# A change to a kernel

A Trainium2 kernel in Tile for eight cores. Each change is traced through the code before it is run; then its result is given, and at the end why.

## The inputs

From the reference program:

~~~python
kernel_name = 'mk_cond_resid_d2_seqx_r4_c43050'
~~~

The reference program's inputs, by name, type and shape, before any split over the cores:

~~~text
x: bfloat16 [64, 64, 256]
cond_1024: bfloat16 [64, 256]
L0_cond_W_q: bfloat16 [256, 256]
L0_cond_b_q: bfloat16 [256]
L0_cond_W_kv: bfloat16 [256, 512]
L0_cond_b_kv: bfloat16 [512]
L0_cond_no_op_k: bfloat16 [1, 16, 1, 16]
L0_cond_no_op_v: bfloat16 [1, 16, 1, 16]
L0_cond_W_proj: bfloat16 [256, 256]
L0_cond_b_proj: bfloat16 [256]
L1_cond_W_z: bfloat16 [256, 256]
L1_cond_U_z: bfloat16 [256, 256]
L1_cond_C_z: bfloat16 [256, 256]
L1_cond_b_z: bfloat16 [256]
L1_cond_W_r: bfloat16 [256, 256]
L1_cond_U_r: bfloat16 [256, 256]
L1_cond_C_r: bfloat16 [256, 256]
L1_cond_b_r: bfloat16 [256]
L1_cond_W: bfloat16 [256, 256]
L1_cond_U: bfloat16 [256, 256]
L1_cond_C: bfloat16 [256, 256]
L1_cond_b: bfloat16 [256]
~~~

## The kernel

This version passes the check below.

~~~python
import ml_dtypes
import numpy as np
from concourse import mybir
BF = mybir.dt.bfloat16
F32 = mybir.dt.float32
ALU = mybir.AluOpType
ACTF = mybir.ActivationFunctionType
ET = mybir.EngineType
T = 64
NB = 8
CH = 16
NCH = T // CH
BIG = -1.0e30
SHIPS = [(0, 16), (16, 32), (32, 48), (48, 56), (56, 60), (60, 63), (63, 64)]
SEM_OF = [0, 0, 0, 1, 2, 3, 4]
SUBS = [(0, 8), (8, 16), (16, 32), (32, 48), (48, 64)]
BEGINS = [2, 7, 16, 32]
def input_shard_spec():
    eight = ("core_a", "core_b", "hbm")
    return {"x": (eight, None, None), "cond_1024": (eight, None)}
def constants():
    p = np.arange(128)[:, None]
    b = np.arange(8)[None, :]
    head = (p // 16 == b).astype(float)
    one = (p == b).astype(float)
    big = np.where((p < NB) & (p != b), BIG, 0.0)
    sv = (p == 1) * 1.0 - (p == 2)
    neg = (p == 0) * -1.0
    v0 = (p == 2) * 1.0
    pad = np.zeros((128, 5))
    return np.concatenate([head, one, big, sv, neg, v0, pad], 1).astype(ml_dtypes.bfloat16)
def kernel(tc, ins, outs):
    nc = tc.nc
    with (
        tc.sbuf_pool(name="w", bufs=1) as wp,
        tc.psum_pool(name="ps", bufs=1) as pp,
    ):
        body(tc, nc, ins, outs[0], wp, pp)
def body(tc, nc, ins, out, wp, pp):
    act, dve, pe, pool, sp = nc.scalar, nc.vector, nc.tensor, nc.gpsimd, nc.sync
    def sb(name, shape, dt=BF):
        return wp.tile(shape, dt, name=name, tag=name)
    def bank(name):
        return pp.tile([128, 512], F32, name=name, tag=name)
    RB = [bank(f"rb{m}") for m in range(2)]
    HB = [bank(f"hb{m}") for m in range(2)]
    ZB = [bank(f"zb{i}") for i in range(2)]
    actp, scr = bank("actp"), bank("scr")
    cst_d = nc.inline_tensor(constants(), name="gru_constants")
    cst = sb("cst", [128, 32])
    hmask, one8, am8 = cst[:, 0:8], cst[:, 8:16], cst[:, 16:24]
    c_sv, c_neg, c_v0, c_e0 = cst[:, 24:25], cst[:, 25:26], cst[:, 26:27], cst[:, 8:9]
    ones, ident = sb("ones", [128, 128]), sb("ident", [128, 128])
    amask = sb("amask", [128, NB, 16])
    condp = sb("condp", [128, 256])
    condT = sb("condT", [128, 2, NB])
    xrow = [sb(f"xrow{c}", [128, 256]) for c in range(NCH)]
    wk, wv = sb("wk", [128, 2, 256]), sb("wv", [128, 2, 256])
    wq, wpj = sb("wq", [128, 2, 256]), sb("wpj", [128, 2, 256])
    W = {g: sb(f"W{g}", [128, 2, 256]) for g in "zrh"}
    C = {g: sb(f"C{g}", [128, 2, 256]) for g in "zrh"}
    U = {g: sb(f"U{g}", [128, 2, 256]) for g in "zrh"}
    ra, rk, rq, rp = (sb(n, [128, 256]) for n in ("ra", "rk", "rq", "rp"))
    rg = {g: sb(f"rg{g}", [128, 256]) for g in "zrh"}
    v0c = sb("v0c", [128, 2])
    bqc, cvec = sb("bqc", [128, 2], F32), sb("cvec", [128, 2], F32)
    vT = {g: sb(f"vT{g}", [128, 2, NB]) for g in "zrh"}
    bd = [[sb(f"bd{s}{m}", [128, NB, 16]) for m in range(2)] for s in range(2)]
    xT = [sb(f"xT{c}", [128, 2, 128]) for c in range(NCH)]
    qT = [sb(f"qT{c}", [128, 2, 128]) for c in range(NCH)]
    wm = [sb(f"wm{c}", [128, 128]) for c in range(NCH)]
    x1T = [sb(f"x1T{c}", [128, 2, 128]) for c in range(NCH)]
    P = [sb(f"P{m}", [128, 128]) for m in range(2)]
    k2 = lambda ap: ap.rearrange("(k p) n -> p k n", p=128)
    row = lambda ap: ap.unsqueeze(0)
    hw = lambda ap: ap.rearrange("a h b d -> (a h b d)")
    flat = lambda t: t[:].rearrange("p b h -> p (b h)")
    tb = lambda ap: ap.rearrange("p (t b) -> p t b", b=NB)
    names = {"z": "_z", "r": "_r", "h": ""}
    def loadx(eng, c):
        eng.dma_start(out=xrow[c][:, :],
                      in_=ins["x"][:, c * CH:(c + 1) * CH, :].rearrange("b t d -> t b d"))
    def mm(o, l, r, start=False):
        pe.matmul(o, l, r, start=start, stop=False, skip_group_check=True)
    def half(w, k, m):
        return w[:, k, m * 128:(m + 1) * 128]
    def rhalf(r, m):
        return r[:, m * 128:(m + 1) * 128]
    def steps(col, n):
        return col.unsqueeze(1).to_broadcast([128, n, NB])
    region = tc.manual_schedule(engines={ET.PE, ET.Activation, ET.DVE, ET.SP, ET.Pool})
    region.__enter__()
    dve.memset(ra[:], 0.0)
    dve.memset(condp[:], 0.0)
    dve.memset(rq[:], 0.0)
    act.preload_act_table(ACTF.Sigmoid)
    sp.dma_start(out=wv[:], in_=k2(ins["L0_cond_W_kv"][:, 256:512]))
    act.dma_start(out=cst[:], in_=cst_d[:, :])
    sp.dma_start(out=condp[0:NB, :], in_=ins["cond_1024"][:, :])
    sp.dma_start(out=wq[:], in_=k2(ins["L0_cond_W_q"]))
    sp.dma_start(out=rq[0:1, :], in_=row(ins["L0_cond_b_q"][:]))
    sp.dma_start(out=wk[:], in_=k2(ins["L0_cond_W_kv"][:, 0:256]))
    sp.dma_start(out=wpj[:], in_=k2(ins["L0_cond_W_proj"]))
    for g in "zhr":
        sp.dma_start(out=C[g][:], in_=k2(ins["L1_cond_C" + names[g]]))
        sp.dma_start(out=W[g][:], in_=k2(ins["L1_cond_W" + names[g]]))
    for g in "rhz":
        sp.dma_start(out=U[g][:], in_=k2(ins["L1_cond_U" + names[g]]))
    for c in range(1, NCH):
        loadx(sp, c)
    dve.memset(rk[:], 0.0)
    dve.memset(ones[:], 1.0)
    for s in (1, 0):
        for m in range(2):
            dve.memset(bd[s][m][:], 0.0)
    dve.memset(rp[:], 0.0)
    for g in "zhr":
        dve.memset(rg[g][:], 0.0)
    loadx(pool, 0)
    pool.dma_start(out=ra[0:2, :], in_=ins["L0_cond_b_kv"][:].rearrange("(a n) -> a n", a=2))
    pool.dma_start(out=ra[2:3, :], in_=row(hw(ins["L0_cond_no_op_v"])))
    pool.dma_start(out=rk[0:1, :], in_=row(hw(ins["L0_cond_no_op_k"])))
    pool.affine_select(ident[:], ones[:], [[-1, 128]], ALU.is_equal, 0.0, base=0, channel_multiplier=1)
    pool.dma_start(out=rp[0:1, :], in_=row(ins["L0_cond_b_proj"][:]))
    for g in "zhr":
        pool.dma_start(out=rg[g][0:1, :], in_=row(ins["L1_cond_b" + names[g]][:]))
    act.copy(amask[:], am8.unsqueeze(2).to_broadcast([128, NB, 16]))
    N0 = SUBS[0][1] * NB
    lo, hi = slice(0, N0), slice(N0, 128)
    T0 = SUBS[0][1]
    km = lambda ap: ap.rearrange("p (m b) -> p m b", m=2)
    def kv(s, o):
        for m in range(2):
            for k in range(2):
                mm(o[:, m, :], half((wk, wv)[s], k, m), condT[:, k, :], start=(m == 0 and k == 0))
            extra = ((ra, c_e0), (rk, c_neg)) if s == 0 else ((ra, c_sv),)
            for r, col in extra:
                mm(o[:, m, :], rhalf(r, m), col.to_broadcast([128, NB]))
    def block_diag(s, o):
        for m in range(2):
            dve.tensor_tensor(bd[s][m][:, :, 8 * m:8 * m + 8],
                              o[:, m].unsqueeze(2).to_broadcast([128, NB, 8]),
                              hmask.unsqueeze(1).to_broadcast([128, NB, 8]), ALU.mult)
    def cond_part(g, o):
        for m in range(2):
            for k in range(2):
                mm(o[:, m, :], half(C[g], k, m), condT[:, k, :], start=(m == 0 and k == 0))
            mm(o[:, m, :], rhalf(rg[g], m), c_e0.to_broadcast([128, NB]))
    def proj_out(g, m, c):
        t0, t1 = SUBS[c]
        if g == "z":
            v = ZB[t0 // 32][:].rearrange("p (t m b) -> p t m b", m=2, b=NB)
            return v[:, t0 % 32:t0 % 32 + t1 - t0, m, :]
        return tb((RB if g == "r" else HB)[m][:, t0 * NB:t1 * NB])
    def cols(c):
        t0, t1 = SUBS[c]
        return t0 // CH, slice((t0 % CH) * NB, (t0 % CH + t1 - t0) * NB)
    def direct_c(g):
        for m in range(2):
            o = proj_out(g, m, 0)
            for k in range(2):
                mm(o, half(C[g], k, m), steps(condT[:, k, :], T0), start=(k == 0 and not (g == "z" and m)))
    def direct_b(g):
        for m in range(2):
            mm(proj_out(g, m, 0), rhalf(rg[g], m), steps(c_e0.to_broadcast([128, NB]), T0))
    ctp = km(scr[:, 0:16])
    for k in range(2):
        mm(ctp[:, k, :], rhalf(condp, k), one8, start=(k == 0))
    dve.tensor_copy(condT[:], ctp)
    xtp = actp[:, 0:128].bitcast(BF).rearrange("p (k n) -> p k n", k=2)
    for k in range(2):
        pe.transpose(xtp[:, k, :], rhalf(xrow[0], k), ident[:])
    act.copy(xT[0][:, :, lo], xtp[:, :, lo])
    act.copy(xT[0][:, :, hi], xtp[:, :, hi])
    kvp = [km(RB[1][:, 0:16]), km(RB[0][:, 0:16])]
    kv(1, kvp[1])
    block_diag(1, kvp[1])
    qb = [ZB[0][:, 0:N0], ZB[1][:, 0:N0]]
    for m in range(2):
        for k in range(2):
            mm(qb[m], half(wq, k, m), xT[0][:, k, lo], start=(k == 0))
        mm(qb[m], rhalf(rq, m), c_e0.to_broadcast([128, N0]))
    act.copy(qT[0][:, 0, lo], qb[0])
    dve.tensor_copy(qT[0][:, 1, lo], qb[1])
    kv(0, kvp[0])
    block_diag(0, kvp[0])
    for m in range(2):
        mm(scr[:, 16 + m:17 + m], rhalf(ra, m), c_v0)
    dve.tensor_copy(v0c[:], scr[:, 16:18])
    Pp = [HB[m][:, 0:128] for m in range(2)]
    for m in range(2):
        for k in range(2):
            mm(Pp[m], flat(bd[1][k]), half(wpj, k, m), start=(k == 0))
    act.copy(P[0][:], Pp[0])
    dve.tensor_copy(P[1][:], Pp[1])
    dps = scr[:, 64:64 + N0]
    mm(tb(dps), flat(amask), steps(one8, T0), start=True)
    for k in range(2):
        mm(dps, flat(bd[0][k]), qT[0][:, k, lo])
    act.activation(wm[0][:, lo], dps, ACTF.Sigmoid)
    cp = RB[0][:, 32:34]
    for m in range(2):
        for k in range(2):
            mm(cp[:, m:m + 1], half(wpj, k, m), v0c[:, k:k + 1])
        mm(cp[:, m:m + 1], rhalf(rp, m), c_e0)
    dve.tensor_copy(cvec[:], cp)
    direct_c("z")
    ob = [RB[1][:, 128:128 + N0], ZB[1][:, 128:128 + N0]]
    mm(ob[1], ident[:], xT[0][:, 1, lo], start=True)
    mm(ob[0], P[0][:], wm[0][:, lo], start=True)
    mm(ob[1], P[1][:], wm[0][:, lo])
    dve.scalar_tensor_tensor(x1T[0][:, 0, lo], ob[0], cvec[:, 0:1], xT[0][:, 0, lo],
                             ALU.add, ALU.add)
    act.activation(x1T[0][:, 1, lo], ob[1], ACTF.Identity, bias=cvec[:, 1:2])
    def proj_v(g, m, c, start=False):
        mm(proj_out(g, m, c), ident[:], steps(vT[g][:, m, :], SUBS[c][1] - SUBS[c][0]), start=start)
    def proj_w(g, m, c, ks=(0, 1), start=False):
        i, cs = cols(c)
        for k in ks:
            mm(proj_out(g, m, c), half(W[g], k, m), tb(x1T[i][:, k, cs]), start=start and k == 0)
    direct_b("z")
    direct_c("h")
    direct_b("h")
    for g in "zh":
        for m in range(2):
            proj_w(g, m, 0)
    direct_c("r")
    def sub_tasks(c):
        ci, cs = cols(c)
        n = cs.stop - cs.start
        nt = n // NB
        def area(m):
            return scr[:, 128 * m:128 * m + n]
        pt = scr[:, 0:128].bitcast(BF).rearrange("p (k n) -> p k n", k=2)
        def T_pe():
            for k in range(2):
                pe.transpose(pt[:, k, :], rhalf(xrow[ci], k), ident[:])
        def T_dve():
            dve.tensor_copy(xT[ci][:], pt)
        def q_pe():
            for m in range(2):
                for k in range(2):
                    mm(area(m), half(wq, k, m), xT[ci][:, k, cs], start=(k == 0 and m == 0))
        def q_act():
            for m in range(2):
                act.activation(qT[ci][:, m, cs], area(m), ACTF.Identity, bias=bqc[:, m:m + 1])
        def d_pe():
            mm(tb(area(0)), flat(amask), steps(one8, nt), start=True)
            for k in range(2):
                mm(area(0), flat(bd[0][k]), qT[ci][:, k, cs])
        def d_act():
            act.activation(wm[ci][:, cs], area(0), ACTF.Sigmoid)
        def o_pe():
            mm(area(0), P[0][:], wm[ci][:, cs], start=True)
            mm(area(1), P[1][:], wm[ci][:, cs])
            mm(area(1), ident[:], xT[ci][:, 1, cs])
        def o_dve():
            dve.scalar_tensor_tensor(x1T[ci][:, 0, cs], area(0), cvec[:, 0:1], xT[ci][:, 0, cs],
                                     ALU.add, ALU.add)
        def o_act():
            act.activation(x1T[ci][:, 1, cs], area(1), ACTF.Identity, bias=cvec[:, 1:2])
        def v_pe(g):
            def f():
                for m in range(2):
                    proj_v(g, m, c, start=(g == "z" and m == 0 and SUBS[c][0] == 32))
            return f
        def w_pe(g, *ms, v=False):
            def f():
                for m in ms:
                    if v:
                        proj_v(g, m, c)
                    proj_w(g, m, c)
            return f
        tasks = [(q_pe, None, q_act, v_pe("z")), (d_pe, None, d_act, v_pe("r")), (o_pe, o_dve, o_act, None)]
        if n <= 64:
            return tasks + [(w_pe("h", 0, 1, v=True), None, None, w_pe("z", 0, 1)),
                            (None, None, None, w_pe("r", 0, 1))]
        return [(T_pe, T_dve, None, None)] + tasks + [
            (w_pe("h", 0, v=True), None, None, w_pe("z", 0)),
            (w_pe("h", 1, v=True), None, None, w_pe("z", 1)),
            (None, None, None, w_pe("r", 0)), (None, None, None, w_pe("r", 1))]
    def cond_tasks():
        vp = {g: km(scr[:, 16 * i:16 * i + 16]) for i, g in enumerate("zhr")}
        bqp = scr[:, 64:66]
        def zh_pe():
            for g in "zh":
                cond_part(g, vp[g])
        def zh_dve():
            for g in "zh":
                dve.tensor_copy(vT[g][:], vp[g])
        def r_all():
            cond_part("r", vp["r"])
            for m in range(2):
                mm(bqp[:, m:m + 1], rhalf(rq, m), c_e0)
            act.copy(vT["r"][:], vp["r"])
            act.copy(bqc[:], bqp)
        return [(zh_pe, zh_dve, None, r_all)]
    hT = sb("hT", [128, T, 16], F32)
    last = len(SHIPS) - 1
    yT = sb("yT", [128, 2, T * NB])
    ship_of = [next(i for i, (a, b) in enumerate(SHIPS) if a <= t < b) for t in range(T)]
    yrow = [sb(f"yrow{i}", [128, 256]) for i in range(last + 1)]
    small = [b - a <= 4 for a, b in SHIPS]
    every = [sb(f"every{i}", [8, 8, b - a, 256] if small[i] else [64, b - a, 256])[:]
             for i, (a, b) in enumerate(SHIPS)]
    zt = [sb(f"zt{i}", [128, 16], F32) for i in range(2)]
    bt = [sb(f"bt{i}", [128, 16]) for i in range(2)]
    at = [sb(f"at{i}", [128, 16]) for i in range(2)]
    rh = [sb(f"rh{i}", [128, 16]) for i in range(2)]
    rs, hs = sb("rs", [128, 8], F32), sb("hs", [128, 8], F32)
    ya, yb = sb("ya", [128, 2, 128]), sb("yb", [128, 2, 128])
    for y in (yT, ya, yb):
        pool.memset(y[:], 0.0)
    ract = [actp[:, 0:8], rs[:]]
    hact = [actp[:, 8:16], hs[:]]
    def zv(t):
        return ZB[t // 32][:, (t % 32) * 16:(t % 32 + 1) * 16]
    def rv(B, t, m):
        return B[m][:, t * 8:(t + 1) * 8]
    H2 = [slice(0, 8), slice(8, 16)]
    yp = [RB[m][:, 0:128] for m in range(2)]
    def rec(g, t, v, ks=(0, 1)):
        for k in ks:
            for m in range(2):
                o = zv(t)[:, H2[m]] if g == "z" else rv(RB if g == "r" else HB, t, m)
                mm(o, half(U[g], k, m), v[:, H2[k]])
    def ycols(t):
        a, b = SHIPS[ship_of[t]]
        cols = slice(a * NB, b * NB)
        tile = yT[:, :, cols]
        if ship_of[t] == last:
            tile = (yb if t == T - 1 else ya)[:, :, 128 - (b - a) * NB:128]
        return tile.rearrange("p m (b t) -> p m b t", b=NB)[:, :, :, t - a]
    def y_task(i):
        a, b = SHIPS[i]
        pt = scr[:, 0:128].bitcast(BF).rearrange("p (m n) -> p m n", m=2)
        w0 = b * NB - 128
        rows = slice((a * NB - w0) // 32 * 32, 128)
        def f():
            for m in range(2):
                pe.transpose(pt[:, m, :], yT[:, m, w0:w0 + 128], ident[:])
        def g():
            act.copy(yrow[i][rows, :].rearrange("p (m n) -> p m n", m=2), pt[rows])
        return (f, None, g, None)
    with tc.collective(replica_groups=[list(range(8))], shared_outs=every,
                       sems=SEM_OF[-1] + 1) as cc:
        def ship(i):
            a, b = SHIPS[i]
            n = b - a
            src = yrow[i][128 - n * NB:128, :]
            to = "b R" if small[i] else "(R b)"
            sem = SEM_OF[i]
            incs.setdefault(sem, []).append((i, cc.remote_dma_broadcast_einops(
                every[i], src, remote_sem=cc.sems[sem],
                repeat=f"R (b t) f -> S {to} t f", sizes={"b": NB})))
            if SEM_OF[i:i + 2] == [sem, sem]:
                return
            got = [j for j, _ in incs[sem]]
            cc.wait_inc(cc.sems[sem], sum(inc for _, inc in incs[sem]), acquire=[every[j] for j in got])
            for j in got:
                t0, t1 = SHIPS[j]
                if small[j]:
                    sp.dma_start(out=out[:, t0:t1, :].rearrange("(r b) t d -> b r (t d)", b=NB),
                                 in_=every[j].rearrange("b r t d -> b r (t d)"))
                    continue
                cuts = [t0, t0 + 6, t0 + 11, t1] if t1 - t0 == 16 else [t0, t1]
                for u0, u1 in zip(cuts, cuts[1:]):
                    sp.dma_start(out=out[:, u0:u1, :], in_=every[j][:, u0 - t0:u1 - t0, :])
        incs = {}
        bg, pending = [], []
        for t in range(T):
            i, j = t % 2, (t + 1) % 2
            if t == 1:
                bg = cond_tasks()
            for c, begin in enumerate(BEGINS, 1):
                if t == begin:
                    bg = bg + sub_tasks(c)
            for s, (a, b) in enumerate(SHIPS[:-1]):
                if t == min(b + 1, T - 1):
                    f, _, g, _ = y_task(s)
                    bg = [(None, None, None, lambda: (f(), g())) if t == b else (f, None, g, None)] + bg
                    pending.append(s)
            task = bg.pop(0) if bg else (None,) * 4
            hp = hT[:, t - 1, :] if t else None
            if t:
                rec("r", t, bt[j], (0,))
                rec("r", t, bt[j], (1,))
                for m in range(2):
                    act.activation(ract[m], rv(RB, t, m), ACTF.Sigmoid)
                rec("z", t, bt[j])
            act.activation(zt[i][:], zv(t), ACTF.Sigmoid)
            if task[0]:
                task[0]()
            if t:
                for m in range(2):
                    dve.tensor_tensor(rh[i][:, H2[m]], ract[m], hp[:, H2[m]], ALU.mult)
                dve.scalar_tensor_tensor(at[i][:], zt[i][:], 1.0, hp, ALU.subtract, ALU.mult,
                                         reverse0=True)
            if task[1]:
                task[1]()
            if t:
                rec("h", t, rh[i], (0,))
                rec("h", t, rh[i], (1,))
            for m in range(2):
                act.activation(hact[m], rv(HB, t, m), ACTF.Tanh)
            if task[2]:
                task[2]()
            if t == 0:
                for m in range(2):
                    proj_w("r", m, 0)
                direct_b("r")
            if t and t + 1 < T:
                rec("r", t + 1, at[i])
                rec("z", t + 1, at[i])
            if task[3]:
                task[3]()
            c, s = divmod(t, CH)
            x1 = x1T[c][:, :, s * NB:(s + 1) * NB]
            v2 = lambda ap: ap.rearrange("p (m b) -> p m b", m=2)
            if t == T - 1:
                ya_last = ya[:, :, 128 - (T - SHIPS[-1][0]) * NB:128].rearrange(
                    "p m (b t) -> p m b t", b=NB)[:, :, :, T - 1 - SHIPS[-1][0]]
                dve.tensor_tensor(ya_last, v2(at[i][:]), x1, ALU.add)
                for m in range(2):
                    mm(yp[m], ya[:, m, :], ident[:], start=True)
            for m in range(2):
                dve.tensor_tensor(ycols(t)[:, m] if t == T - 1 else bt[i][:, H2[m]],
                                  hact[m], zt[i][:, H2[m]], ALU.mult)
            if t < T - 1:
                if t:
                    dve.tensor_tensor(hT[:, t, :], bt[i][:], at[i][:], ALU.add)
                else:
                    dve.tensor_copy(hT[:, t, :], bt[i][:])
                pool.tensor_tensor(ycols(t), v2(hT[:, t, :]), x1, ALU.add)
            for s in pending:
                ship(s)
            pending.clear()
        assert not bg
        for m in range(2):
            mm(yp[m], yb[:, m, :], ident[:])
        for m, copy in enumerate((dve.tensor_copy, act.copy)):
            copy(yrow[last][96:128, m * 128:(m + 1) * 128], yp[m][96:128, :])
        ship(last)
    region.__exit__(None, None, None)
~~~

## The check

Each version is built for the chip and then run in the instruction-level simulator with its race detector on. The run must end, and the outputs must be finite and agree with the reference within bounds. A version can fail by a data race, a semaphore race, a deadlock, NaN or inf, wrong values, a read of memory that it has not written, or a refusal by the build. The simulator fills memory that was never written with NaN and refuses most reads of bytes that still belong to an earlier tile. Tile gives a tile its slot at its first write; tiles of one tag take their slots in the order in which the code first writes them, while other ready work may be reordered; a deadlock over slots is found when the kernel is built. The race detector takes semaphore waits and drains, with what follows from them, as order. Queue order serves between TensorE's matmuls and transposes, except in the row-tile case below; on another engine it does not order a compute instruction's write after an earlier compute instruction's read, whatever the distance. It also counts as data races, when nothing orders them, two engines on one PSUM bank and 32-partition quadrant, reads included; two matmuls from different row tiles of one tiling mode into one bank and quadrant; and two Pool instructions in which different Q7 cores both read or both write the same 16 partitions, the cores being counted from each operand's start partition. A wait on an engine's compute instruction covers its earlier compute instructions. Most reads of SBUF or PSUM bytes last written under another tensor's name are refused, padding included.

## Change 1, to the kernel above

~~~diff
--- before.py
+++ after.py
@@ -1,5 +1,3 @@
-import ml_dtypes
-import numpy as np
 from concourse import mybir
 BF = mybir.dt.bfloat16
 F32 = mybir.dt.float32
@@ -10,25 +8,14 @@
 NB = 8
 CH = 16
 NCH = T // CH
-BIG = -1.0e30
+BIG = -2.0 ** 100
 SHIPS = [(0, 16), (16, 32), (32, 48), (48, 56), (56, 60), (60, 63), (63, 64)]
 SEM_OF = [0, 0, 0, 1, 2, 3, 4]
 SUBS = [(0, 8), (8, 16), (16, 32), (32, 48), (48, 64)]
-BEGINS = [2, 7, 16, 32]
+BEGINS = [3, 8, 16, 32]
 def input_shard_spec():
     eight = ("core_a", "core_b", "hbm")
     return {"x": (eight, None, None), "cond_1024": (eight, None)}
-def constants():
-    p = np.arange(128)[:, None]
-    b = np.arange(8)[None, :]
-    head = (p // 16 == b).astype(float)
-    one = (p == b).astype(float)
-    big = np.where((p < NB) & (p != b), BIG, 0.0)
-    sv = (p == 1) * 1.0 - (p == 2)
-    neg = (p == 0) * -1.0
-    v0 = (p == 2) * 1.0
-    pad = np.zeros((128, 5))
-    return np.concatenate([head, one, big, sv, neg, v0, pad], 1).astype(ml_dtypes.bfloat16)
 def kernel(tc, ins, outs):
     nc = tc.nc
     with (
@@ -46,12 +33,12 @@
     HB = [bank(f"hb{m}") for m in range(2)]
     ZB = [bank(f"zb{i}") for i in range(2)]
     actp, scr = bank("actp"), bank("scr")
-    cst_d = nc.inline_tensor(constants(), name="gru_constants")
-    cst = sb("cst", [128, 32])
-    hmask, one8, am8 = cst[:, 0:8], cst[:, 8:16], cst[:, 16:24]
-    c_sv, c_neg, c_v0, c_e0 = cst[:, 24:25], cst[:, 25:26], cst[:, 26:27], cst[:, 8:9]
     ones, ident = sb("ones", [128, 128]), sb("ident", [128, 128])
+    one8, c_e0, c_v0 = ident[:, 0:8], ident[:, 0:1], ident[:, 2:3]
+    hmask = sb("hmask", [128, 8], F32)
     amask = sb("amask", [128, NB, 16])
+    pick = sb("pick", [128, 2])
+    c_sv, c_neg = pick[:, 0:1], pick[:, 1:2]
     condp = sb("condp", [128, 256])
     condT = sb("condT", [128, 2, NB])
     xrow = [sb(f"xrow{c}", [128, 256]) for c in range(NCH)]
@@ -90,15 +77,14 @@
         return col.unsqueeze(1).to_broadcast([128, n, NB])
     region = tc.manual_schedule(engines={ET.PE, ET.Activation, ET.DVE, ET.SP, ET.Pool})
     region.__enter__()
+    dve.memset(ones[:], 1.0)
+    dve.memset(condp[:], 0.0)
     dve.memset(ra[:], 0.0)
-    dve.memset(condp[:], 0.0)
-    dve.memset(rq[:], 0.0)
     act.preload_act_table(ACTF.Sigmoid)
     sp.dma_start(out=wv[:], in_=k2(ins["L0_cond_W_kv"][:, 256:512]))
-    act.dma_start(out=cst[:], in_=cst_d[:, :])
+    loadx(act, 0)
     sp.dma_start(out=condp[0:NB, :], in_=ins["cond_1024"][:, :])
     sp.dma_start(out=wq[:], in_=k2(ins["L0_cond_W_q"]))
-    sp.dma_start(out=rq[0:1, :], in_=row(ins["L0_cond_b_q"][:]))
     sp.dma_start(out=wk[:], in_=k2(ins["L0_cond_W_kv"][:, 0:256]))
     sp.dma_start(out=wpj[:], in_=k2(ins["L0_cond_W_proj"]))
     for g in "zhr":
@@ -109,22 +95,28 @@
     for c in range(1, NCH):
         loadx(sp, c)
     dve.memset(rk[:], 0.0)
-    dve.memset(ones[:], 1.0)
-    for s in (1, 0):
-        for m in range(2):
-            dve.memset(bd[s][m][:], 0.0)
+    dve.memset(rq[:], 0.0)
     dve.memset(rp[:], 0.0)
     for g in "zhr":
         dve.memset(rg[g][:], 0.0)
-    loadx(pool, 0)
+    dve.memset(amask[:], 0.0)
+    dve.memset(amask[0:NB], BIG)
+    dve.scalar_tensor_tensor(amask[:], one8.unsqueeze(2).to_broadcast([128, NB, 16]), -BIG, amask[:],
+                             ALU.mult, ALU.add)
+    dve.tensor_tensor(c_sv, ident[:, 1:2], c_v0, ALU.subtract)
+    dve.tensor_scalar(c_neg, c_e0, -1.0, None, ALU.mult)
+    dve.tensor_reduce(hmask[:], ident[:].rearrange("p (h d) -> p h d", h=8), mybir.AxisListType.X, ALU.add)
+    for s in (1, 0):
+        for m in range(2):
+            dve.memset(bd[s][m][:], 0.0)
+    pool.affine_select(ident[:], ones[:], [[-1, 128]], ALU.is_equal, 0.0, base=0, channel_multiplier=1)
     pool.dma_start(out=ra[0:2, :], in_=ins["L0_cond_b_kv"][:].rearrange("(a n) -> a n", a=2))
     pool.dma_start(out=ra[2:3, :], in_=row(hw(ins["L0_cond_no_op_v"])))
     pool.dma_start(out=rk[0:1, :], in_=row(hw(ins["L0_cond_no_op_k"])))
-    pool.affine_select(ident[:], ones[:], [[-1, 128]], ALU.is_equal, 0.0, base=0, channel_multiplier=1)
+    pool.dma_start(out=rq[0:1, :], in_=row(ins["L0_cond_b_q"][:]))
     pool.dma_start(out=rp[0:1, :], in_=row(ins["L0_cond_b_proj"][:]))
     for g in "zhr":
         pool.dma_start(out=rg[g][0:1, :], in_=row(ins["L1_cond_b" + names[g]][:]))
-    act.copy(amask[:], am8.unsqueeze(2).to_broadcast([128, NB, 16]))
     N0 = SUBS[0][1] * NB
     lo, hi = slice(0, N0), slice(N0, 128)
     T0 = SUBS[0][1]
@@ -179,11 +171,12 @@
     for m in range(2):
         for k in range(2):
             mm(qb[m], half(wq, k, m), xT[0][:, k, lo], start=(k == 0))
+    kv(0, kvp[0])
+    block_diag(0, kvp[0])
+    for m in range(2):
         mm(qb[m], rhalf(rq, m), c_e0.to_broadcast([128, N0]))
     act.copy(qT[0][:, 0, lo], qb[0])
     dve.tensor_copy(qT[0][:, 1, lo], qb[1])
-    kv(0, kvp[0])
-    block_diag(0, kvp[0])
     for m in range(2):
         mm(scr[:, 16 + m:17 + m], rhalf(ra, m), c_v0)
     dve.tensor_copy(v0c[:], scr[:, 16:18])
@@ -282,19 +275,18 @@
     def cond_tasks():
         vp = {g: km(scr[:, 16 * i:16 * i + 16]) for i, g in enumerate("zhr")}
         bqp = scr[:, 64:66]
-        def zh_pe():
-            for g in "zh":
+        def zr_pe():
+            for g in "zr":
                 cond_part(g, vp[g])
-        def zh_dve():
-            for g in "zh":
-                dve.tensor_copy(vT[g][:], vp[g])
-        def r_all():
-            cond_part("r", vp["r"])
             for m in range(2):
                 mm(bqp[:, m:m + 1], rhalf(rq, m), c_e0)
+        def zr_act():
+            act.copy(vT["z"][:], vp["z"])
             act.copy(vT["r"][:], vp["r"])
             act.copy(bqc[:], bqp)
-        return [(zh_pe, zh_dve, None, r_all)]
+        def h_dve():
+            dve.tensor_copy(vT["h"][:], vp["h"])
+        return [(zr_pe, None, zr_act, lambda: cond_part("h", vp["h"])), (None, h_dve, None, None)]
     hT = sb("hT", [128, T, 16], F32)
     last = len(SHIPS) - 1
     yT = sb("yT", [128, 2, T * NB])
@@ -370,11 +362,14 @@
         bg, pending = [], []
         for t in range(T):
             i, j = t % 2, (t + 1) % 2
-            if t == 1:
+            if t == 2:
                 bg = cond_tasks()
             for c, begin in enumerate(BEGINS, 1):
                 if t == begin:
-                    bg = bg + sub_tasks(c)
+                    new = sub_tasks(c)
+                    if bg:
+                        new[0] = (new[0][0], bg.pop()[1], *new[0][2:])
+                    bg = bg + new
             for s, (a, b) in enumerate(SHIPS[:-1]):
                 if t == min(b + 1, T - 1):
                     f, _, g, _ = y_task(s)
@@ -387,13 +382,16 @@
                 rec("r", t, bt[j], (1,))
                 for m in range(2):
                     act.activation(ract[m], rv(RB, t, m), ACTF.Sigmoid)
-                rec("z", t, bt[j])
-            act.activation(zt[i][:], zv(t), ACTF.Sigmoid)
+                if t > 1:
+                    rec("z", t, bt[j])
+            if t != 1:
+                act.activation(zt[i][:], zv(t), ACTF.Sigmoid)
             if task[0]:
                 task[0]()
             if t:
                 for m in range(2):
                     dve.tensor_tensor(rh[i][:, H2[m]], ract[m], hp[:, H2[m]], ALU.mult)
+            if t > 1:
                 dve.scalar_tensor_tensor(at[i][:], zt[i][:], 1.0, hp, ALU.subtract, ALU.mult,
                                          reverse0=True)
             if task[1]:
@@ -401,8 +399,14 @@
             if t:
                 rec("h", t, rh[i], (0,))
                 rec("h", t, rh[i], (1,))
+            if t == 1:
+                rec("z", t, bt[j])
             for m in range(2):
                 act.activation(hact[m], rv(HB, t, m), ACTF.Tanh)
+            if t == 1:
+                act.activation(zt[i][:], zv(t), ACTF.Sigmoid)
+                dve.scalar_tensor_tensor(at[i][:], zt[i][:], 1.0, hp, ALU.subtract, ALU.mult,
+                                         reverse0=True)
             if task[2]:
                 task[2]()
             if t == 0:
~~~

### Trace

1. Hunks in order.
 - The imports and `constants()` go. `BIG` becomes `-2.0 ** 100`, `BEGINS` becomes `[3, 8, 16, 32]`.
 - The tile `cst` goes. `one8`, `c_e0`, `c_v0` become views of `ident`; `hmask` (F32 [128,8]) and `pick` ([128,2]) are new SBUF tiles.
 - Prologue: `ones`, `condp`, `ra` memsets first; `loadx(act, 0)` replaces the `cst` load; the `rq` DMA moves to the Pool queue.
 - DVE now builds `amask`, `c_sv`, `c_neg`, `hmask`; the `bd` memsets follow; `pool.affine_select(ident...)` heads the Pool list.
 - The bias matmul of `qb` moves behind `kv(0, ...)` and `block_diag(0, ...)`.
 - `cond_tasks` becomes two tasks, z and r first and h after them, in bank `scr`.
 - Conditional work starts at t=2, and its last DVE function is merged into the first task of the next sub-chunk.
 - At t=1 the z recurrence, its sigmoid and `at` are issued later.

2. Constants. `amask[0:NB]` is set to -2^100, then the op computes `one8 * 2^100 + amask`. For a proper identity, the diagonal of rows 0 to 7 gives 0 and the rest -2^100; rows 8 and up have no one in columns 0 to 7, so they stay 0. A power of two is exact in bf16. `hmask` sums 16 columns per group: row p gets 1 at p//16, as before. `pick` gives +1 on row 1 and -1 on row 2, and -1 on row 0. The arithmetic closes, provided `ident` holds the identity.

3. Who writes `ident` before these reads? The tile is written by one line only: `pool.affine_select(ident[:], ones[:], ...)`. The order of the new prologue is:
 - `dve.memset(amask[:], 0.0)` and `dve.memset(amask[0:NB], BIG)`
 - `dve.scalar_tensor_tensor(amask[:], one8...` with `one8 = ident[:, 0:8]`
 - `dve.tensor_tensor(c_sv, ident[:, 1:2], c_v0, ALU.subtract)`
 - `dve.tensor_scalar(c_neg, c_e0, ...)`
 - `dve.tensor_reduce(hmask[:], ident[:].rearrange(...), ...)`
 - four `bd` memsets
 - only then `pool.affine_select(ident[:], ...)`.
 So four DVE instructions that read `ident` are traced before its first writer.

4. Could the two queues sort this out, since Pool is free early and `ones` is the first DVE memset? Dependencies come from the history of tile accesses as the code issues them. When the `amask` op is recorded, `ident` has no earlier write, so no read-after-write wait can be made. The later `affine_select` sees earlier readers and gets a write-after-read wait: Pool waits for DVE, not DVE for Pool. The region fixes the engine order but supplies no writer. DVE therefore reads `ident` bytes that nobody has written. The bytes have no slot from a first write either, since the slot is given at that write. This holds on every schedule.

5. Does the value matter? `amask` would become NaN in rows 0 to 127 through `mult` then `add`, and `hmask` and `pick` likewise. `block_diag` multiplies by `hmask`, and `d_pe` uses `flat(amask)`, so the poison would reach every output. The unwritten read comes before any of those results.

6. Rest of the prologue. `loadx(act, 0)` fills `xrow[0]` before the transposes. `rq` is memset on DVE before its Pool DMA in the code, so the row load follows the zeroing. `ra`, `rk`, `rp` and `rg` are likewise zeroed first. `condp` too. These close.

7. The `qb` hunk. `qb[m]` lies in ZB[0] and ZB[1]; `kv(0, kvp[0])` starts in RB[0], another bank, so no `first_mm` clears the bits of `qb`. The later bias matmul adds on set bits. The Trainium skill's PSUM page gives this add-where-set rule. `qT[0]` is copied after the bias. Closed.

8. `cond_tasks` in `scr`. `enumerate("zhr")` puts z at 0:16, h at 16:32, r at 32:48; `bqp` is 64:66. `zr_pe` starts z, then r; r's start clears bits, not data, and z is already complete. `bqp` finds its bits clear and overwrites. At t=2, `zr_act` is `task[2]`, ahead of `cond_part("h", ...)` in `task[3]`. These values survive.

9. Where is h read? At t=2 the first task is popped, leaving `[(None, h_dve, None, None)]`. At t=3 `BEGINS[0]` fires: `new = sub_tasks(1)`, and `new[0] = (new[0][0], bg.pop()[1], ...)` gives `(q_pe, h_dve, q_act, v_pe("z"))`. SUBS[1] is (8, 16), so n=64 and there is no T task in front. `task[0]` is called before `task[1]`, so `q_pe` writes first. Its `area(0)` is `scr[:, 0:64]`, which covers 16:32, with start=True on the first matmul. Then `h_dve` copies `vp["h"]`, columns of the query projection rather than the h conditioning. `vT["h"]` is wrong, and `proj_v("h", ...)` spreads it over steps 8 to 63. This is a second fault, of wrong values; the two accesses are ordered, so it is no race.

10. The t=1 hunk. `zt[1]` and `at[1]` are skipped early and made after the tanh; `rec("z", 1, bt[0])` precedes that sigmoid. `rec("r", 2, at[i])` comes later, after `at[1]` is written. The product with `zt[i]` also comes later. Closed.

11. `BEGINS`. Sub-chunk 1 runs its five tasks at t=3 to 7; `bg` is empty at t=8. `w_pe("r", 0, 1)` falls in `task[3]` at t=7, before the r gate reads column 8. Later sub-chunks keep 16 and 32. Closed.

12. Weighing. Two faults stand. The `h_dve` merge would give a wrong `vT["h"]` at t=3, and wrong values from step 8 onwards. The reads of `ident` before its sole write come in the prologue, far earlier, and are certain on every schedule. The forecast is failure by a read of memory never written, met first at the `amask` `scalar_tensor_tensor`; NaN from it, or a refusal while building, are the lesser alternatives.

Verdict before the run: it reads memory that it has not written, or goes out of bounds (chance of passing: 3 in 100).

### Result

The version read memory that it had not written, or went out of bounds.

~~~text
concourse.bass_interp.WorkerFailure: Worker process crashed during simulation: 1 (exit code 1), 3 (exit code 1), 4 (exit code 1), 5 (exit code 1), 6 (exit code 1), 7 (exit code 1), 8 (exit code 1)
Worker 1 raised RuntimeError: Attempt to read data for sbuf tensor ident_109 (id: 7) accessed memory that's uninitialized
(The other workers' errors are in this exception's `raised`, and on stderr.)
~~~

## Trying a fix

Steps 3 and 4 found this: the message's uninitialized `ident_109` on worker 1 is tile `ident`, read by DVE before `affine_select`. That writer must precede the `amask` group. Step 9's hidden overwrite needs h outside `scr[:, 0:64]` and `scr[:, 128:192]`; columns 80:96 serve.

~~~diff
--- before.py
+++ after.py
@@ -100,4 +100,5 @@
     for g in "zhr":
         dve.memset(rg[g][:], 0.0)
+    pool.affine_select(ident[:], ones[:], [[-1, 128]], ALU.is_equal, 0.0, base=0, channel_multiplier=1)
     dve.memset(amask[:], 0.0)
     dve.memset(amask[0:NB], BIG)
@@ -110,5 +111,4 @@
         for m in range(2):
             dve.memset(bd[s][m][:], 0.0)
-    pool.affine_select(ident[:], ones[:], [[-1, 128]], ALU.is_equal, 0.0, base=0, channel_multiplier=1)
     pool.dma_start(out=ra[0:2, :], in_=ins["L0_cond_b_kv"][:].rearrange("(a n) -> a n", a=2))
     pool.dma_start(out=ra[2:3, :], in_=row(hw(ins["L0_cond_no_op_v"])))
@@ -274,5 +274,5 @@
             (None, None, None, w_pe("r", 0)), (None, None, None, w_pe("r", 1))]
     def cond_tasks():
-        vp = {g: km(scr[:, 16 * i:16 * i + 16]) for i, g in enumerate("zhr")}
+        vp = {g: km(scr[:, 40 * i:40 * i + 16]) for i, g in enumerate("zrh")}
         bqp = scr[:, 64:66]
         def zr_pe():
~~~

The DVE reads now wait for the identity. In `scr`, z takes 0:16, r 40:56, `bqp` 64:66 and h 80:96, so `q_pe` clears h's bits but leaves its data for `h_dve`. No tile or bank is added. The remaining risks are the newly reached DVE forms, `tensor_reduce` above all, and a further hidden fault in the later t=1 gate order; both look small. Chance of passing: 88 in 100.

The patched version passed the check.

The run confirms that the three edits together pass; the patched version was not run on a chip. The early `affine_select` cures the unwritten read: the same DVE reads now follow a recorded write. The new `scr` columns cure step 9's overwrite by the recount, but no run tested that edit alone. The patch adds no more order than the data needs and gives up no part of the change, the merge of `h_dve` included.

## Why change 1 failed

Tile derives waits from the access history in code order. A read traced before a tile's only writer therefore gets no wait for that writer, and the later write waits for the read. This rule comes from Tile's dependency tracking and the check.

The passing kernel took `one8` and the masks from `cst`, loaded by `act.dma_start(out=cst[:], ...)`; `ident` was first read by the PE transposes, issued after its `affine_select`. On a chip, by the code, `amask`, `pick` and `hmask` would be computed from leftover bytes (not run).

The trace in hindsight. The forecast was right, and steps 3 and 4 decided it.

Step 7 is false where it says "`kv(0, kvp[0])` starts in RB[0]". `kvp = [km(RB[1][:, 0:16]), km(RB[0][:, 0:16])]`, so it starts in RB[1]. That is still another bank than ZB[0] and ZB[1], so the closing holds.

The second fault of step 9 recounts correctly, but no run showed it: the failing run stopped at the unwritten read, and the patched version no longer has it.

To carry over. When a change gives a tile new readers or moves its writer, as when constants loaded by DMA become views of a tile built on the chip, check that the bytes each reader takes are written earlier in the code, on whatever queue: Tile's dependencies follow the order in which the code issues the accesses.
